# A change to a kernel

A Trainium2 kernel in raw Bass. Each change is traced through the code before it is run; then its result is given, and at the end why.

## The inputs

From the reference program:

~~~python
kernel_name = 'mk_gnn_resnorm_d4_gnn_r8_ea9a6d'
~~~

The reference program's inputs, by name, type and shape:

~~~text
x: float32 [12500, 128]
src: int32 [200000]
dst: int32 [200000]
edge_attr_50: float32 [200000, 50]
edge_weight: float32 [200000]
L0_gnn_W: float32 [128, 128]
L0_gnn_att_src: float32 [4, 32]
L0_gnn_att_dst: float32 [4, 32]
L0_gnn_bias: float32 [128]
L1_gnn_mlp_w0: float32 [128, 50]
L1_gnn_mlp_b0: float32 [128]
L1_gnn_mlp_w2: float32 [128, 128]
L1_gnn_mlp_b2: float32 [128]
L1_gnn_lin1_w: float32 [128, 128]
L1_gnn_lin2_w: float32 [128, 128]
L1_gnn_lin2_b: float32 [128]
L1_gnn_lin_w: float32 [128, 128]
L1_gnn_lin_b: float32 [128]
L2_gnn_W_proj: float32 [128, 128]
L2_gnn_a_src: float32 [1, 4, 32]
L2_gnn_a_tgt: float32 [1, 4, 32]
L2_gnn_bias: float32 [128]
L3_gnn_W1: float32 [128, 128]
L3_gnn_b1: float32 [128]
L3_gnn_W2: float32 [128, 64]
L3_gnn_b2: float32 [64]
L3_gnn_W3: float32 [64, 128]
L3_gnn_b3: float32 [128]
L3_gnn_W4: float32 [128, 128]
L3_gnn_b4: float32 [128]
~~~

## The kernel

This version passes the check below. Parts that the changes do not touch are left out, as marked.

~~~python
from contextlib import ExitStack
import concourse.bass as bass
from concourse import mybir
ALU = mybir.AluOpType
ACT = mybir.ActivationFunctionType
AX = mybir.AxisListType.X
F32 = mybir.dt.float32
BF16 = mybir.dt.bfloat16
I32 = mybir.dt.int32
RMAX = bass.bass_isa.ReduceOp.max
N_NODES, N_EDGES, D, NF, HID, HEADS = 12500, 200000, 128, 50, 64, 4
C = D // HEADS
LANES = 128
ET = -(-N_EDGES // LANES)
REAL_NT = -(-N_NODES // LANES)
NT = 100
DUMMY = REAL_NT
GS = 8
NB = 4
STEP_COLS = -(-(ET + REAL_NT - 1) // LANES)
STEPS = STEP_COLS * LANES
GROUPS = STEPS // GS
AW = 136
BIG = 1e30
SAFE_RANGE = 60.0
LN_EPS = 1e-5
LOG_1E16 = 36.841361487904734
NM_GROUPS = NT // 2
PASSES = [("attend", 133, 132), ("filter", 128, 128), ("attend", 132, 132),
          ("plain", 128, 128), ("plain", 64, 64), ("plain", 64, 64), ("plain", 128, 128)]
FIRST = {"attend": -1, "filter": -2, "plain": -1}
PRODUCTS = [("x", 128, 136, False), ("x", 128, 128, False), ("acc", 128, 128, False), ("acc", 128, 128, False),
            ("x", 128, 136, False), ("x", 128, 128, True), ("acc", 128, 64, True), ("acc", 64, 128, False),
            ("acc", 128, 128, True)]
W_OF = [0, 2, 3, 4, 1, 5, 6, 7, 8]
BIASES = ["L0_gnn_bias", "L1_gnn_lin2_b", "L1_gnn_lin_b", "L2_gnn_bias", "L3_gnn_b1", "L3_gnn_b2", "L3_gnn_b3", "L3_gnn_b4"]
PI = 3.141592653589793
EXP_AND_LN = 6
ROUND = 12582912.0
N_CONST = 16 + 9 + 2 + 8 + 4
BLOCKS = [(s, c) for s in range(3) for c in range(STEP_COLS)]
N_BLOCKS = -(-len(BLOCKS) // 4)
def build(nc, a, out, force_general=False, layers=4):
    with ExitStack() as ctx:
        def sb(name, shape, dt=F32):
            return ctx.enter_context(nc.sbuf_tensor(name, shape, dt))
        def sem(name):
            return ctx.enter_context(nc.semaphore(name))
        def dram(name, shape, dt=F32):
            return nc.dram_tensor(name, shape, dt).ap()
        tables = [dram(f"table{n}", [NT * LANES, w]) for n, w in enumerate([132, 128, 132, 128, 64, 64, 128])]
        plan_rows = dram("plan_rows", [2, ET])
        node_tile_dram = dram("node_tile_dram", [STEPS], I32)
        edge_tile_dram = dram("edge_tile_dram", [STEPS], I32)
        x = sb("x", [LANES, NT, D])
        acc = sb("acc", [LANES, NT, AW])
        rows = sb("rows", [LANES, NB, GS, AW])
        onehot = sb("onehot", [LANES, NB, GS, LANES])
        work = sb("work", [LANES, 5120])
        src_idx = sb("src_idx", [LANES, STEPS], I32)
        dst_loc = sb("dst_loc", [LANES, STEPS])
        edge_w = sb("edge_w", [LANES, STEPS])
        idx_buf = sb("idx_buf", [LANES, NB, GS], I32)
        node_tile = sb("node_tile", [1, STEPS], I32)
        edge_tile = sb("edge_tile", [1, STEPS], I32)
        adc = sb("adc", [LANES, NT, 2 * HEADS])
        weights = sb("weights", [LANES, 9, AW])
# ... lines 68 to 75 left out
        iota_i = sb("iota_i", [LANES, LANES], I32)
        iota_f = sb("iota_f", [LANES, LANES])
        part_i = sb("part_i", [LANES, STEP_COLS], I32)
        step_no = sb("step_no", [LANES, STEP_COLS])
# ... lines 80 to 102 left out
        ps_t = ctx.enter_context(nc.psum_tensor("ps_t", [LANES, 2, 512], F32))
        ps_a = ctx.enter_context(nc.psum_tensor("ps_a", [LANES, 2, 512], F32))
        ps_m = ctx.enter_context(nc.psum_tensor("ps_m", [LANES, 4, 512], F32))
# ... lines 106 to 162 left out
        idx_copied = sem("idx_copied")
        gathered = [sem(f"gathered{b}") for b in range(NB)]
        onehot_ready = sem("onehot_ready")
        turned = sem("turned")
        turned_kept = sem("turned_kept")
# ... lines 168 to 171 left out
        msg_ready = sem("msg_ready")
        part_ready = sem("part_ready")
        part_added = sem("part_added")
        pool_turn = sem("pool_turn")
# ... lines 176 to 178 left out
        ssp_ready = sem("ssp_ready")
        layer2_ready = sem("layer2_ready")
        layer2_used = sem("layer2_used")
        b2_made = sem("b2_made")
        b2_in = sem("b2_in")
# ... lines 184 to 194 left out
        edge_x = [work[0:NF, 3072 + 1024 * b:4096 + 1024 * b] for b in range(2)]
        flat = onehot[:, :, :, :].rearrange("p b k n -> p (b k n)")
        start_b, jump_b, cmp_b = flat[:, 0:ET], flat[:, ET:2 * ET], work[:, 0:ET]
        rows_flat = rows[:, :, :, :].rearrange("p b k n -> p (b k n)")
        dst_list, src_list, w_list = rows_flat[:, 0:STEPS], rows_flat[:, STEPS:2 * STEPS], flat[:, 0:STEPS]
        dst_list_f, src_list_f = flat[:, STEPS:2 * STEPS], work[:, 0:STEPS]
        acc_flat = acc[:, :, :].rearrange("p t w -> p (t w)")
        first_i, last_i, first_f, last_f, span_row, start_row, jump_row, ones_e = [
            acc_flat[0:1, n * ET:(n + 1) * ET] for n in range(8)]
        weights_t = [rows_flat[:, 2 * STEPS + LANES * n:2 * STEPS + LANES * (n + 1)] for n in range(2)]
        heads = lambda ap: ap.rearrange("p t (h c) -> p t h c", c=C)
        spread_heads = lambda ap, n: ap.unsqueeze(3).to_broadcast([LANES, n, HEADS, C])
        over_nodes = lambda ap, w: ap.unsqueeze(2).to_broadcast([LANES, NT, w])
        over_tiles = lambda n, w: bias[:, n, 0:w].unsqueeze(1).to_broadcast([LANES, NT, w])
        ATTEND = {0: 0, 2: 1}
        ssp_tmp = [f[:, 0:25 * D].rearrange("p (t f) -> p t f", f=D) for f in (rows_flat, flat)]
        block = ctx.enter_context(nc.Block())
        class Turn:
            def __init__(self, j, i=None, u=None):
                self.j, self.i, self.u = j, i, u
            def has(self, d):
                return self.i is not None or 0 <= self.j + d < GROUPS
            def g(self, d):
                return self.j + d
            def b(self, d, n=NB):
                return ((self.j if self.i is None else self.u) + d) % n
            def before(self, d, n=NB):
                return (self.j + d) // n if self.i is None else self.i * (NB // n) + (self.u + d) // n
        def over_groups(eng, body, first=-1):
            for j in range(first, 1):
                body(Turn(j))
            turns = (GROUPS - NB) // NB
            with eng.Fori(0, turns) as i:
                for u in range(1, 1 + NB):
                    body(Turn(i * NB + u, i, u))
            for j in range(1 + turns * NB, GROUPS + 1):
                body(Turn(j))
        def registers(engine, ap, top):
            return nc.values_load_multi_w_load_instructions(
                ap, engines=[engine], min_val=0, max_val=top,
                skip_runtime_bounds_check_because="the plan keeps it below that")[1]
        @block.sync
        def _(sp):
            with nc.allow_non_contiguous_dma("one element of each edge tile"):
                sp.dma_start(first_i.bitcast(I32), dst_rows[:, 0:1].rearrange("t e -> e t")).then_inc(ends_in, 16)
                sp.dma_start(last_i.bitcast(I32), dst_rows[:, LANES - 1:LANES].rearrange("t e -> e t")).then_inc(ends_in, 16)
            sp.dma_start(x[:, :, :], a["x"].rearrange("(t p) f -> p t f", p=LANES)).then_inc(x_in, 16)
            sp.wait_ge(zeroed, 1)
            n_const = 0
            def const(dst, src):
                nonlocal n_const
                n_const += 1
                sp.dma_start(dst, src).then_inc(consts_in, 16)
# ... lines 248 to 258 left out
            for n, name in enumerate(BIASES):
                w = a[name].shape[0]
                const(bias[:, n, 0:w], a[name].rearrange("(o f) -> o f", o=1).to_broadcast([LANES, w]))
            const(mlp_w0[:, :], a["L1_mlp_w0T"])
            const(mlp_w2[:, :], a["L1_mlp_w2T"])
# ... lines 264 to 269 left out
            sp.wait_ge(plan_out, 32)
            sp.dma_start(start_b, plan_rows[0:1, :].to_broadcast([LANES, ET])).then_inc(plan_in, 16)
            sp.dma_start(jump_b, plan_rows[1:2, :].to_broadcast([LANES, ET])).then_inc(plan_in, 16)
            sp.wait_ge(plan_ready, 1)
            with nc.allow_non_contiguous_dma("13 columns"):
# ... lines 275 to 279 left out
            def table(n):
                sp.wait_ge(table_made, n + 1)
                w = tables[n].shape[1]
                sp.dma_start(tables[n].rearrange("(t p) w -> p t w", p=LANES), acc[:, :, 0:w]).then_inc(table_out, 16)
            def edge_features(g, b):
                sp.wait_ge(layer1_ready, g * 2 + 2)
                tile = registers(mybir.EngineType.SP, edge_tile[0:1, bass.ds(g * GS, GS)], ET - 1)
                for k in range(GS):
                    sp.dma_start(edge_x[b][:, LANES * k:LANES * k + LANES],
                                 a["edge_attr_t"][bass.ds(tile[k], 1), :, :].rearrange("o f e -> (o f) e")
                                 ).then_inc(edge_in[b], 16)
            sp.wait_ge(tiles_in, 32)
# ... lines 292 to 308 left out
        def _(pool):
# ... lines 310 to 316 left out
            for c in range(STEP_COLS):
                for dst, src in ((dst_list.bitcast(I32), dst_rows), (src_list.bitcast(I32), src_rows), (w_list, w_rows)):
                    pool.indirect_dma_start(dst[:, LANES * c:LANES * (c + 1)], None, src,
                                            bass.IndirectOffsetOnAxis(step_edge_i[:, c:c + 1], 0)).then_inc(lists_in, 16)
            def general_shift(n):
                flagged = pool.value_load(flag[0:1, 0:1], min_val=0, max_val=1)
                with pool.If(flagged == 1):
                    with pool.Fori(0, STEPS) as s:
                        pool.wait_ge(gen_idx[n], s + 1)
                        pool.sem_inc(pool_turn, 1)
                        pool.indirect_dma_start(rows[:, 0, 0, 0:132], None, tables[2 * n],
                                                bass.IndirectOffsetOnAxis(idx_buf[:, 0, 0:1], 0)).then_inc(gen_in[n], 16)
                with pool.Else():
                    pool.nop()
                pool.nop()
            def gathers(n):
# ... lines 333 to 340 left out
                with pool.Fori(0, GROUPS // NB) as i:
                    for b in range(NB):
                        pool.wait_ge(idx_copied, n * GROUPS + i * NB + b + 1)
                        pool.sem_inc(pool_turn, 1)
                        for k in range(GS):
                            pool.indirect_dma_start(rows[:, b, k, 0:w], None, tables[n],
                                                    bass.IndirectOffsetOnAxis(idx_buf[:, b, k:k + 1], 0)
                                                    ).then_inc(gathered[b], 16)
            for n in range((0, 1, 2, 3, 7)[layers]):
                gathers(n)
# ... lines 351 to 354 left out
        def _(pe):
# ... lines 356 to 374 left out
            def product(m):
                _, k, w, _ = PRODUCTS[m]
                base = m * NM_GROUPS
                def turn(v, b):
                    pe.wait_ge(nm_copied, base + v + 1)
                    pe.wait_ge(nm_staged, base + v + 1)
                    for t in range(2):
                        mm = pe.transpose(ps_t[:, b, LANES * t:LANES * t + LANES],
                                          stage[b][:, LANES * t:LANES * t + LANES], ident[:, :])
                    mm.then_inc(nm_turned, 1)
                def multiply(v, b):
                    pe.wait_ge(nm_copied, base + v + 3)
                    pe.wait_ge(nm_kept, base + v + 1)
                    for t in range(2):
                        mm = pe.matmul(ps_a[:, b, w * t:w * t + w], xt[b][0:k, LANES * t:LANES * t + LANES],
                                       weights[0:k, W_OF[m], 0:w], start=True, stop=True)
                    mm.then_inc(nm_done, 1)
                turn(0, 0)
                with pe.Fori(0, NM_GROUPS // 2 - 1) as i:
                    for u in range(2):
                        turn(i * 2 + u + 1, (u + 1) % 2)
                        multiply(i * 2 + u, u)
                turn(NM_GROUPS - 1, 1)
                multiply(NM_GROUPS - 2, 0)
                multiply(NM_GROUPS - 1, 1)
            def general_shift(n):
                pe.wait_ge(flag_made, n + 1)
                flagged = pe.value_load(flag[0:1, 0:1], min_val=0, max_val=1)
                with pe.If(flagged == 1):
                    with pe.Fori(0, STEPS) as s:
                        pe.wait_ge(gen_made[n], s + 1)
                        for h in range(HEADS):
                            mm = pe.transpose(ps_t[:, 0, LANES * h:LANES * h + LANES], onehot[:, 0, 2 + h, :], ident[:, :])
                        mm.then_inc(gen_turned[n], 1)
                with pe.Else():
                    pe.nop()
                pe.nop()
            def sums(n):
                kind, w, _ = PASSES[n]
                def main(T):
                    g, b = T.g(-1), T.b(-1)
                    if kind != "attend":
                        pe.wait_ge(onehot_ready, n * GROUPS + g + 1)
                    if kind == "filter":
                        pe.wait_ge(layer2_used, g * 2 + 4)
                    elif kind == "plain":
                        pe.wait_ge(gathered[b], 16 * GS * (n * (GROUPS // NB) + T.before(-1) + 1))
                    else:
                        pe.wait_ge(msg_ready, ATTEND[n] * GROUPS + g + 1)
                    for k in range(GS):
                        pe.wait_ge(part_added, n * STEPS + g * GS + k + 1)
                        mm = pe.matmul(ps_m[:, k % 4, 0:w], onehot[:, b, k, :], rows[:, b, k, 0:w], start=True, stop=True)
                        mm.then_inc(part_ready, 1)
                def attend(T):
                    if T.has(1):
                        g, b, b2 = T.g(1), T.b(1), T.b(1, 2)
                        pe.wait_ge(onehot_ready, n * GROUPS + g + 1)
                        for q in range(2):
                            pe.wait_ge(turned_kept, ATTEND[n] * 2 * GROUPS + g * 2 + q + 1)
                            for k in range(4):
                                mm = pe.transpose(ps_t[:, q, LANES * k:LANES * k + LANES], onehot[:, b, 4 * q + k, :], ident[:, :])
                            mm.then_inc(turned, 1)
                    if T.has(-1):
                        main(T)
                    if T.has(1):
                        tile = registers(mybir.EngineType.PE, node_tile[0:1, bass.ds(g * GS, GS)], NT - 1)
                        pe.wait_ge(turned_kept, ATTEND[n] * 2 * GROUPS + g * 2 + 4)
                        pe.wait_ge(scored, ATTEND[n] * GROUPS + g + 1)
                        for k in range(GS):
                            mm = pe.matmul(ps_a[:, b2, 2 * HEADS * k:2 * HEADS * (k + 1)],
                                           onehot_t[b2][:, LANES * k:LANES * k + LANES],
                                           adc[:, bass.ds(tile[k], 1), :].rearrange("p o f -> p (o f)"), start=True, stop=True)
                        mm.then_inc(dst_ready, 1)
                def edge_filter(T):
                    if T.has(2):
                        g, b2 = T.g(2), T.b(2, 2)
                        pe.wait_ge(edge_in[b2], 16 * GS * (T.before(2, 2) + 1))
                        for q in range(2):
                            pe.wait_ge(act_chain, g * 8 + 2 * (q + 1))
                            mm = pe.matmul(ps_t[:, q, :], mlp_w0[:, :], edge_x[b2][:, 512 * q:512 * q + 512], start=True, stop=True)
                            mm.then_inc(layer1_ready, 1)
                    if T.has(-1):
                        main(T)
                    if T.has(1):
                        g, b2 = T.g(1), T.b(1, 2)
                        for q in range(2):
                            pe.wait_ge(layer2_used, g * 2 + q + 1)
                            pe.wait_ge(ssp_ready, g * 2 + q + 3)
                            for k in range(4):
                                dst = ps_a[:, q, LANES * k:LANES * k + LANES]
                                pe.matmul(dst, ones_three[:, :], b2_three[:, :], start=True, stop=False)
                                mm = pe.matmul(dst, ssp_r[b2][q][:, LANES * k:LANES * k + LANES], mlp_w2[:, :],
                                               start=False, stop=True)
                            mm.then_inc(layer2_ready, 1)
                def plain(T):
                    if T.has(-1):
                        main(T)
                over_groups(pe, {"attend": attend, "filter": edge_filter, "plain": plain}[kind], FIRST[kind])
            pe.wait_ge(mix_kept, 1)
            product(0)
            general_shift(0)
            sums(0)
            if layers > 1:
                product(1)
                pe.wait_ge(b2_in, 48)
                sums(1)
                product(2)
                product(3)
            if layers > 2:
                product(4)
                general_shift(1)
                sums(2)
            if layers > 3:
                product(5)
                sums(3)
                product(6)
                sums(4)
                sums(5)
                product(7)
# ... lines 494 to 496 left out
        def _(act):
# ... lines 498 to 500 left out
            act.wait_ge(phase_made, 1)
            act.activation(edge_w[:, :], edge_w[:, :], ACT.Sin, scale=PI).then_inc(sine_made, 1)
            def product(m):
                src = PRODUCTS[m][0]
                base = m * NM_GROUPS
                rows_of = x if src == "x" else acc
                def put(v, b):
                    act.wait_ge(nm_turned, base + v + 1)
                    act.copy(stage[b].rearrange("p (t f) -> p t f", t=2), rows_of[:, bass.ds(v * 2, 2), 0:D]).then_inc(nm_staged, 1)
                def copy(v, b):
                    act.wait_ge(nm_turned, base + v + 3)
                    act.wait_ge(nm_done, base + v + 1)
                    act.copy(xt[b], ps_t[:, b, 0:2 * LANES]).then_inc(nm_copied, 1)
                act.wait_ge(nm_from, m + 1)
                put(0, 0)
                with act.Fori(0, NM_GROUPS // 2 - 1) as i:
                    for u in range(2):
                        put(i * 2 + u + 1, (u + 1) % 2)
                        copy(i * 2 + u, u)
                put(NM_GROUPS - 1, 1)
                copy(NM_GROUPS - 2, 0)
                copy(NM_GROUPS - 1, 1)
            def indices(n, g, b):
                act.wait_ge(part_ready, n * STEPS + g * GS + GS)
                act.copy(idx_buf[:, b, :], src_idx[:, bass.ds(g * GS, GS)]).then_inc(idx_copied, 1)
            def ahead(n, T):
                if T.i is None and T.j < 0:
                    for g in range(3 if T.j == -1 else 0):
                        indices(n, g, g)
                elif T.has(3):
                    indices(n, T.g(3), T.b(3))
            def sums(n):
                def attend(T):
                    if T.has(1):
                        g, b2 = T.g(1), T.b(1, 2)
                        act.wait_ge(dst_ready, ATTEND[n] * GROUPS + g + 1)
                        for q in range(2):
                            act.wait_ge(turned, ATTEND[n] * 2 * GROUPS + g * 2 + q + 1)
                            act.copy(onehot_t[b2][:, 512 * q:512 * q + 512], ps_t[:, q, :]).then_inc(turned_kept, 1)
                    if T.has(0):
                        act.wait_ge(scored, ATTEND[n] * GROUPS + T.g(0) + 3)
                        act.activation(rows[:, T.b(0), :, D:D + HEADS], score[:, :, :], ACT.Exp).then_inc(exp_ready, 1)
                    ahead(n, T)
                def edge_filter(T):
                    ahead(n, T)
                    if T.has(2):
                        g, b2 = T.g(2), T.b(2, 2)
                        step = g * 8 + 8
                        for q in range(2):
                            act.wait_ge(layer1_ready, g * 2 + q + 5)
                            act.wait_ge(layer2_ready, g * 2 + q + 1)
                            act.activation(ssp_r[b2][q], ps_t[:, q, :], ACT.Relu, bias=mlp_b0[:, 0:1]).then_inc(act_chain, 1)
                            act.wait_ge(ssp_ready, g * 2 + q + 1)
                            act.activation(ssp_a[q], ps_t[:, q, :], ACT.Abs, bias=mlp_b0[:, 0:1]).then_inc(act_chain, 1)
                        for q in range(2):
                            act.wait_ge(act_chain, step + 2 * (q + 1))
                            act.activation(ssp_a[q], ssp_a[q], ACT.Exp, scale=-1.0).then_inc(act_chain, 1)
                        for q in range(2):
                            act.wait_ge(act_chain, step + 4 + q + 1)
                            act.activation(ssp_a[q], ssp_a[q], ACT.Ln, scale=0.5, bias=half_eps[:, 0:1]).then_inc(act_chain, 1)
                def plain(T):
                    ahead(n, T)
                kind = PASSES[n][0]
                over_groups(act, {"attend": attend, "filter": edge_filter, "plain": plain}[kind], FIRST[kind])
            def norm(l):
                act.wait_ge(centred, l + 1)
                act.activation(acc[:, :, 0:D], x[:, :, :], ACT.Square).then_inc(squared, 1)
                act.wait_ge(var_made, l + 1)
                act.activation(stat[:, :], stat[:, :], ACT.Sqrt).then_inc(root_made, 1)
            product(0)
            act.wait_ge(self_scored, 1)
            act.activation(acc[:, :, D:D + HEADS], node4[:, :, :], ACT.Exp).then_inc(self_exp, 1)
            sums(0)
            act.wait_ge(tanh_asked, 1)
            act.activation(acc[:, :, 0:D], acc[:, :, 0:D], ACT.Tanh).then_inc(tanh_done, 1)
            norm(0)
            if layers > 1:
                product(1)
                act.add_instruction(mybir.InstLoadActFuncSet(
                    name=nc.get_next_instruction_name(), act_func_set_id=EXP_AND_LN, ins=[], outs=[]))
                sums(1)
                product(2)
                act.wait_ge(ssp_asked, 1)
                for q in range(4):
                    if q >= 2:
# ... lines 586 to 613 left out
        def _(dve):
            counts = {}
            def link(ins, s=made):
                counts[s.name] = counts.get(s.name, 0) + 1
                ins.then_inc(s, 1)
                dve.wait_ge(s, counts[s.name])
            dve.sem_inc(part_added, 4)
            dve.sem_inc(nm_kept, 2)
            dve.sem_inc(scored, 2)
            dve.sem_inc(ssp_ready, 2)
            dve.sem_inc(layer2_used, 2)
            dve.memset(ones_three[:, :], 1.0)
            dve.memset(half_eps[:, :], 0.5)
            dve.memset(ones_e, 1.0)
            dve.wait_ge(iotas, 1)
            dve.tensor_copy(iota_f[:, :], iota_i[:, :])
            link(dve.tensor_copy(step_no[:, :], part_i[:, :]))
            link(dve.tensor_scalar(ident[:, :], iota_f[:, :], step_no[:, 0:1], None, ALU.is_equal), consts_made)
            dve.wait_ge(ends_in, 32)
            for i_row, f_row in ((first_i, first_f), (last_i, last_f)):
# ... lines 634 to 678 left out
            def product(m):
                _, _, w, scaled = PRODUCTS[m]
                base = m * NM_GROUPS
                with dve.Fori(0, NM_GROUPS // 2) as i:
                    for u in range(2):
                        dve.wait_ge(nm_done, base + i * 2 + u + 3)
                        v = i * 2 + u
                        src = ps_a[:, u, 0:2 * w].rearrange("p (t w) -> p t w", t=2)
                        dst = acc[:, bass.ds(v * 2, 2), 0:w]
                        if scaled:
                            ins = dve.tensor_tensor(dst, src, inv_root[:, bass.ds(v * 2, 2)].unsqueeze(2).to_broadcast([LANES, 2, w]), ALU.mult)
                        else:
                            ins = dve.tensor_copy(dst, src)
                        ins.then_inc(nm_kept, 1)
                dve.wait_ge(nm_kept, base + NM_GROUPS + 2)
            def table_ready(n):
                dve.drain().then_inc(table_made, 1)
                dve.wait_ge(table_out, 16 * (n + 1))
            def general_shift(n):
                with dve.Fori(0, STEPS) as s:
                    at = s * 8
                    dve.tensor_copy(idx_buf[:, 0, 0:1], src_idx[:, bass.ds(s, 1)]).then_inc(gen_idx[n], 1)
                    one, off = onehot[:, 0, 0, :], onehot[:, 0, 1, :]
                    dve.tensor_scalar(one, iota_f[:, :], dst_loc[:, bass.ds(s, 1)], None, ALU.is_equal).then_inc(gen_chain[n], 1)
                    dve.wait_ge(gen_chain[n], at + 1)
                    dve.tensor_scalar(off, one, BIG, -BIG, ALU.mult, ALU.add).then_inc(gen_chain[n], 1)
                    dve.wait_ge(gen_chain[n], at + 2)
                    dve.wait_ge(gen_in[n], s * 16 + 16)
                    for h in range(HEADS):
                        dve.scalar_tensor_tensor(onehot[:, 0, 2 + h, :], one, rows[:, 0, 0, D + h:D + h + 1], off,
                                                 ALU.mult, ALU.add).then_inc(gen_chain[n], 1)
                    dve.wait_ge(gen_chain[n], at + 6)
                    dve.sem_inc(gen_made[n], 1)
                    tile = registers(mybir.EngineType.DVE, node_tile[0:1, bass.ds(s, 1)], NT - 1)[0]
                    dve.wait_ge(gen_turned[n], s + 1)
                    dve.tensor_reduce(score[:, 0, :], ps_t[:, 0, :].rearrange("p (h e) -> p h e", h=HEADS), AX, ALU.max).then_inc(gen_chain[n], 1)
                    dve.wait_ge(gen_chain[n], at + 7)
                    shift = adc[:, bass.ds(tile, 1), HEADS:2 * HEADS].rearrange("p o h -> p (o h)")
                    dve.tensor_tensor(shift, shift, score[:, 0, :], ALU.max).then_inc(gen_chain[n], 1)
                    dve.wait_ge(gen_chain[n], at + 8)
            def shifts(n):
# ... lines 720 to 723 left out
                link(dve.tensor_reduce(extremes[:, HEADS:2 * HEADS], src_score.rearrange("p t h -> p h t"), AX, ALU.min))
                link(dve.tensor_scalar(extremes[:, HEADS:2 * HEADS], extremes[:, HEADS:2 * HEADS], -1.0, None, ALU.mult), extremes_made)
                dve.wait_ge(extremes_reduced, k + 1)
                link(dve.tensor_tensor(spread[:, :], extremes_all[:, 0:HEADS], extremes_all[:, HEADS:2 * HEADS], ALU.add))
                link(dve.tensor_reduce(flag_f[:, :], spread[:, :], AX, ALU.max))
                link(dve.tensor_scalar(flag_f[:, :], flag_f[:, :], -1.0 if force_general else SAFE_RANGE, None, ALU.is_gt))
                link(dve.tensor_copy(flag[:, :], flag_f[:, :]), flag_made)
                flagged = dve.value_load(flag[0:1, 0:1], min_val=0, max_val=1)
                shift = adc[:, :, HEADS:2 * HEADS]
                with dve.If(flagged == 1):
                    if n == 0:
                        dve.tensor_copy(shift, src_score).then_inc(shift_made, 1)
                    else:
                        dve.memset(shift, -BIG).then_inc(shift_made, 1)
                    dve.wait_ge(shift_made, k + 1)
                    general_shift(k)
                with dve.Else():
                    dve.tensor_copy(shift, extremes_all[:, 0:HEADS].unsqueeze(1).to_broadcast([LANES, NT, HEADS])).then_inc(shift_made, 1)
                dve.nop()
                dve.wait_ge(shift_made, k + 1)
                link(dve.tensor_tensor(node4[:, :, :], shift, adc[:, :, 0:HEADS], ALU.add))
                link(dve.scalar_tensor_tensor(shift, node4[:, :, :], 0.2, node4[:, :, :], ALU.mult, ALU.max))
            def sums(n):
                kind, _, w = PASSES[n]
                def one_hots(T):
                    if T.has(1):
                        g, b = T.g(1), T.b(1)
                        dve.wait_ge(part_ready, n * STEPS + g * GS + GS)
                        dve.tensor_tensor(onehot[:, b, :, :],
                                          iota_f[:, :].unsqueeze(1).to_broadcast([LANES, GS, LANES]),
                                          dst_loc[:, bass.ds(g * GS, GS)].unsqueeze(2).to_broadcast([LANES, GS, LANES]),
                                          ALU.is_equal).then_inc(onehot_ready, 1)
                def add_parts(T):
                    if T.has(-1):
                        g = T.g(-1)
                        tile = registers(mybir.EngineType.DVE, node_tile[0:1, bass.ds(g * GS, GS)], NT - 1)
                        for k in range(GS):
                            s = n * STEPS + g * GS + k
                            dve.wait_ge(part_ready, s + NB * GS + 1)
                            dve.wait_ge(part_added, s + 4)
                            dst = acc[:, bass.ds(tile[k], 1), 0:w_add].rearrange("p o f -> p (o f)")
                            dve.tensor_tensor(dst, dst, ps_m[:, k % 4, 0:w_add], ALU.add).then_inc(part_added, 1)
                w_add = PASSES[n][1]
                def attend(T):
                    one_hots(T)
                    if T.has(0):
                        g, b, b2 = T.g(0), T.b(0), T.b(0, 2)
                        at = (ATTEND[n] * GROUPS + g) * 5
                        dst_scores = ps_a[:, b2, 0:2 * HEADS * GS].rearrange("p (k w) -> p k w", w=2 * HEADS)
                        dve.wait_ge(gathered[b], 16 * GS * (n * (GROUPS // NB) + T.before(0) + 1))
                        dve.wait_ge(dst_ready, ATTEND[n] * GROUPS + g + 3)
                        dve.tensor_tensor(score2[:, :, :], rows[:, b, :, D:D + HEADS], dst_scores[:, :, 0:HEADS], ALU.add).then_inc(score_chain, 1)
                        dve.wait_ge(score_chain, at + 1)
                        dve.scalar_tensor_tensor(score3[:, :, :], score2[:, :, :], 0.2, score2[:, :, :], ALU.mult, ALU.max).then_inc(score_chain, 1)
                        dve.wait_ge(score_chain, at + 2)
                        dve.tensor_tensor(score2[:, :, :], score3[:, :, :], dst_scores[:, :, HEADS:2 * HEADS], ALU.subtract).then_inc(score_chain, 1)
                        if n == 2:
                            outside = edge_w[:, bass.ds(g * GS, GS)].unsqueeze(2).to_broadcast([LANES, GS, HEADS])
                            dve.tensor_tensor(score3[:, :, :], score3[:, :, :], outside, ALU.add).then_inc(score_chain, 1)
                            dve.wait_ge(score_chain, at + 4)
                            dve.tensor_tensor(best[:, :, :], best[:, :, :], score3[:, :, :], ALU.max).then_inc(score_chain, 1)
                            dve.wait_ge(score_chain, at + 5)
                        else:
                            dve.sem_inc(score_chain, 2)
                            dve.wait_ge(score_chain, at + 5)
                        dve.tensor_scalar(score[:, :, :], score2[:, :, :], 0.0, None, ALU.min).then_inc(scored, 1)
                    add_parts(T)
                    if T.has(0):
                        dve.wait_ge(exp_ready, ATTEND[n] * GROUPS + g + 1)
                        msg = rows[:, b, :, 0:D].rearrange("p k (h c) -> p k h c", c=C)
                        dve.tensor_tensor(msg, msg, spread_heads(rows[:, b, :, D:D + HEADS], GS), ALU.mult).then_inc(msg_ready, 1)
                def edge_filter(T):
                    if T.has(0):
                        g, b = T.g(0), T.b(0)
                        dve.wait_ge(gathered[b], 16 * GS * (n * (GROUPS // NB) + T.before(0) + 1))
                        for q in range(2):
                            dve.wait_ge(layer2_ready, g * 2 + q + 5)
                            for k in range(4 * q, 4 * q + 4):
                                row = rows[:, b, k, 0:D]
                                ins = dve.scalar_tensor_tensor(row, ps_a[:, q, LANES * (k % 4):LANES * (k % 4) + LANES],
                                                               edge_w[:, bass.ds(g * GS + k, 1)], row, ALU.mult, ALU.mult)
                            ins.then_inc(layer2_used, 1)
                    add_parts(T)
                    one_hots(T)
                    if T.has(2):
                        g, b2 = T.g(2), T.b(2, 2)
                        for q in range(2):
                            dve.wait_ge(act_chain, g * 8 + 8 + 6 + q + 1)
                            dve.tensor_tensor(ssp_r[b2][q], ssp_r[b2][q], ssp_a[q], ALU.add).then_inc(ssp_ready, 1)
                def plain(T):
                    one_hots(T)
                    add_parts(T)
                over_groups(dve, {"attend": attend, "filter": edge_filter, "plain": plain}[kind], FIRST[kind])
                dve.wait_ge(part_added, (n + 1) * STEPS + 4)
            def norm(l):
                link(dve.tensor_reduce(stat[:, :], x[:, :, :], AX, ALU.add))
                link(dve.tensor_scalar(stat[:, :], stat[:, :], 1.0 / D, None, ALU.mult))
                link(dve.tensor_tensor(x[:, :, :], x[:, :, :], over_nodes(stat[:, :], D), ALU.subtract), centred)
                dve.wait_ge(squared, l + 1)
                link(dve.tensor_reduce(stat[:, :], feats, AX, ALU.add))
                link(dve.tensor_scalar(stat[:, :], stat[:, :], 1.0 / D, LN_EPS, ALU.mult, ALU.add), var_made)
                dve.wait_ge(root_made, l + 1)
                link(dve.reciprocal(stat2[:, :], stat[:, :]))
                link(dve.tensor_tensor(x[:, :, :], x[:, :, :], over_nodes(stat2[:, :], D), ALU.mult))
            def ask_product(m):
                dve.drain().then_inc(nm_from, 1)
                product(m)
            def over_sums(denominator):
                link(dve.reciprocal(node4[:, :, :], denominator))
                link(dve.tensor_tensor(heads(feats), heads(feats), spread_heads(node4[:, :, :], NT), ALU.mult))
            dve.wait_ge(consts_in, 16 * N_CONST)
            for n in range(3):
                link(dve.tensor_copy(b2_parts[:, n, :], mlp_b2[:, :]))
                link(dve.tensor_tensor(mlp_b2[:, :], mlp_b2[:, :], b2_parts[:, n, :], ALU.subtract), made if n < 2 else b2_made)
# ... lines 838 to 843 left out
            link(dve.tensor_tensor(node4[:, :, :], self_score, adc[:, :, 0:HEADS], ALU.add))
            link(dve.scalar_tensor_tensor(node4b[:, :, :], node4[:, :, :], 0.2, node4[:, :, :], ALU.mult, ALU.max))
            link(dve.tensor_tensor(node4[:, :, :], node4b[:, :, :], adc[:, :, HEADS:2 * HEADS], ALU.subtract), self_scored)
            dve.wait_ge(self_exp, 1)
            dve.tensor_tensor(heads(feats), heads(feats), spread_heads(self_score, NT), ALU.mult)
            link(dve.memset(acc[:, :, D + HEADS:D + HEADS + 1], 1.0))
            sums(0)
            dve.tensor_copy(degree[:, :].unsqueeze(2), acc[:, :, D + HEADS:D + HEADS + 1])
            link(dve.tensor_scalar(node4b[:, :, :], self_score, 1e-16, None, ALU.add))
            over_sums(node4b[:, :, :])
            link(dve.tensor_tensor(feats, feats, over_tiles(0, D), ALU.add), tanh_asked)
# ... lines 855 to 871 left out
            if layers > 2:
                link(dve.tensor_scalar(work[:, 0:STEPS], dst_loc[:, :], -0.5, -BIG, ALU.is_lt, ALU.mult))
                link(dve.tensor_scalar(edge_w[:, :], dst_loc[:, :], LANES - 0.5, -BIG, ALU.is_gt, ALU.mult))
                link(dve.tensor_tensor(edge_w[:, :], edge_w[:, :], work[:, 0:STEPS], ALU.add))
                link(dve.memset(best[:, :, :], -BIG))
                ask_product(4)
# ... lines 878 to 882 left out
                dve.wait_ge(best_reduced, 1)
                link(dve.tensor_scalar(node4[:, :, :], adc[:, :, HEADS:2 * HEADS], best_all[:, 1:2], -1.0, ALU.subtract, ALU.mult))
                link(dve.tensor_scalar(node4[:, :, :], node4[:, :, :], -LOG_1E16, 85.0, ALU.add, ALU.min), guard_asked)
                dve.wait_ge(guard_exp, 1)
# ... lines 887 to 893 left out
                def rescale(w):
                    f = acc[:, :, 0:w]
                    link(dve.tensor_tensor(f, f, over_nodes(inv_root[:, :], w), ALU.mult))
                def add_bias(n, w):
                    f = acc[:, :, 0:w]
                    link(dve.tensor_tensor(f, f, over_tiles(n, w), ALU.add))
                def relu():
                    link(dve.tensor_scalar(feats, feats, 0.0, None, ALU.max))
# ... lines 902 to 930 left out
_OUT = (N_NODES, D)
def kernel(**inputs):
# ... lines 933 to 954 left out
    for name, v in lay.items():
        v = _np.ascontiguousarray(v)
        arrays[f"in_{name}_dram"] = v
        args[name] = nc.dram_tensor(f"in_{name}_dram", v.shape, _mybir.dt.from_np(v.dtype), kind="ExternalInput").ap()
    out = nc.dram_tensor("out_0_dram", _OUT, F32, kind="ExternalOutput").ap()
# ... lines 960 to 963 left out
~~~

## The check

Each version is built for the chip and then run in the instruction-level simulator with its race detector on. The run must end, and the outputs must be finite and agree with the reference within bounds. A version can fail by a data race, a semaphore race, a deadlock, NaN or inf, wrong values, a read of memory that it has not written, or a refusal by the build. The simulator fills memory that was never written with NaN and refuses most reads of bytes that still belong to an earlier tile.

## Change 1, to the kernel above

~~~diff
--- before.py
+++ after.py
@@ -28,7 +28,6 @@
 NM_GROUPS = NT // 2
 PASSES = [("attend", 133, 132), ("filter", 128, 128), ("attend", 132, 132),
           ("plain", 128, 128), ("plain", 64, 64), ("plain", 64, 64), ("plain", 128, 128)]
-FIRST = {"attend": -1, "filter": -2, "plain": -1}
 PRODUCTS = [("x", 128, 136, False), ("x", 128, 128, False), ("acc", 128, 128, False), ("acc", 128, 128, False),
             ("x", 128, 136, False), ("x", 128, 128, True), ("acc", 128, 64, True), ("acc", 64, 128, False),
             ("acc", 128, 128, True)]
@@ -220,8 +219,8 @@
                 return ((self.j if self.i is None else self.u) + d) % n
             def before(self, d, n=NB):
                 return (self.j + d) // n if self.i is None else self.i * (NB // n) + (self.u + d) // n
-        def over_groups(eng, body, first=-1):
-            for j in range(first, 1):
+        def over_groups(eng, body):
+            for j in range(-2, 1):
                 body(Turn(j))
             turns = (GROUPS - NB) // NB
             with eng.Fori(0, turns) as i:
@@ -469,7 +468,7 @@
                 def plain(T):
                     if T.has(-1):
                         main(T)
-                over_groups(pe, {"attend": attend, "filter": edge_filter, "plain": plain}[kind], FIRST[kind])
+                over_groups(pe, {"attend": attend, "filter": edge_filter, "plain": plain}[kind])
             pe.wait_ge(mix_kept, 1)
             product(0)
             general_shift(0)
@@ -542,7 +541,6 @@
                         act.activation(rows[:, T.b(0), :, D:D + HEADS], score[:, :, :], ACT.Exp).then_inc(exp_ready, 1)
                     ahead(n, T)
                 def edge_filter(T):
-                    ahead(n, T)
                     if T.has(2):
                         g, b2 = T.g(2), T.b(2, 2)
                         step = g * 8 + 8
@@ -558,10 +556,11 @@
                         for q in range(2):
                             act.wait_ge(act_chain, step + 4 + q + 1)
                             act.activation(ssp_a[q], ssp_a[q], ACT.Ln, scale=0.5, bias=half_eps[:, 0:1]).then_inc(act_chain, 1)
+                    ahead(n, T)
                 def plain(T):
                     ahead(n, T)
                 kind = PASSES[n][0]
-                over_groups(act, {"attend": attend, "filter": edge_filter, "plain": plain}[kind], FIRST[kind])
+                over_groups(act, {"attend": attend, "filter": edge_filter, "plain": plain}[kind])
             def norm(l):
                 act.wait_ge(centred, l + 1)
                 act.activation(acc[:, :, 0:D], x[:, :, :], ACT.Square).then_inc(squared, 1)
@@ -745,27 +744,28 @@
                 link(dve.scalar_tensor_tensor(shift, node4[:, :, :], 0.2, node4[:, :, :], ALU.mult, ALU.max))
             def sums(n):
                 kind, _, w = PASSES[n]
-                def one_hots(T):
-                    if T.has(1):
-                        g, b = T.g(1), T.b(1)
-                        dve.wait_ge(part_ready, n * STEPS + g * GS + GS)
-                        dve.tensor_tensor(onehot[:, b, :, :],
-                                          iota_f[:, :].unsqueeze(1).to_broadcast([LANES, GS, LANES]),
-                                          dst_loc[:, bass.ds(g * GS, GS)].unsqueeze(2).to_broadcast([LANES, GS, LANES]),
-                                          ALU.is_equal).then_inc(onehot_ready, 1)
-                def add_parts(T):
+                def one_hot(T, k):
+                    if T.has(2):
+                        g, b = T.g(2), T.b(2)
+                        if k == 0:
+                            dve.wait_ge(part_ready, n * STEPS + g * GS + GS)
+                        ins = dve.tensor_scalar(onehot[:, b, k, :], iota_f[:, :], dst_loc[:, bass.ds(g * GS + k, 1)], None, ALU.is_equal)
+                        if k == GS - 1:
+                            ins.then_inc(onehot_ready, 1)
+                def add_parts(T, between):
                     if T.has(-1):
                         g = T.g(-1)
                         tile = registers(mybir.EngineType.DVE, node_tile[0:1, bass.ds(g * GS, GS)], NT - 1)
-                        for k in range(GS):
+                    for k in range(GS):
+                        if T.has(-1):
                             s = n * STEPS + g * GS + k
                             dve.wait_ge(part_ready, s + NB * GS + 1)
                             dve.wait_ge(part_added, s + 4)
                             dst = acc[:, bass.ds(tile[k], 1), 0:w_add].rearrange("p o f -> p (o f)")
                             dve.tensor_tensor(dst, dst, ps_m[:, k % 4, 0:w_add], ALU.add).then_inc(part_added, 1)
+                        between(k)
                 w_add = PASSES[n][1]
                 def attend(T):
-                    one_hots(T)
                     if T.has(0):
                         g, b, b2 = T.g(0), T.b(0), T.b(0, 2)
                         at = (ATTEND[n] * GROUPS + g) * 5
@@ -787,33 +787,34 @@
                             dve.sem_inc(score_chain, 2)
                             dve.wait_ge(score_chain, at + 5)
                         dve.tensor_scalar(score[:, :, :], score2[:, :, :], 0.0, None, ALU.min).then_inc(scored, 1)
-                    add_parts(T)
+                    add_parts(T, lambda k: one_hot(T, k))
                     if T.has(0):
                         dve.wait_ge(exp_ready, ATTEND[n] * GROUPS + g + 1)
                         msg = rows[:, b, :, 0:D].rearrange("p k (h c) -> p k h c", c=C)
                         dve.tensor_tensor(msg, msg, spread_heads(rows[:, b, :, D:D + HEADS], GS), ALU.mult).then_inc(msg_ready, 1)
                 def edge_filter(T):
-                    if T.has(0):
-                        g, b = T.g(0), T.b(0)
-                        dve.wait_ge(gathered[b], 16 * GS * (n * (GROUPS // NB) + T.before(0) + 1))
-                        for q in range(2):
-                            dve.wait_ge(layer2_ready, g * 2 + q + 5)
-                            for k in range(4 * q, 4 * q + 4):
-                                row = rows[:, b, k, 0:D]
-                                ins = dve.scalar_tensor_tensor(row, ps_a[:, q, LANES * (k % 4):LANES * (k % 4) + LANES],
-                                                               edge_w[:, bass.ds(g * GS + k, 1)], row, ALU.mult, ALU.mult)
-                            ins.then_inc(layer2_used, 1)
-                    add_parts(T)
-                    one_hots(T)
+                    def message(k):
+                        if T.has(0):
+                            g, b, q = T.g(0), T.b(0), k // 4
+                            if k == 0:
+                                dve.wait_ge(gathered[b], 16 * GS * (n * (GROUPS // NB) + T.before(0) + 1))
+                            if k % 4 == 0:
+                                dve.wait_ge(layer2_ready, g * 2 + q + 5)
+                            row = rows[:, b, k, 0:D]
+                            ins = dve.scalar_tensor_tensor(row, ps_a[:, q, LANES * (k % 4):LANES * (k % 4) + LANES],
+                                                           edge_w[:, bass.ds(g * GS + k, 1)], row, ALU.mult, ALU.mult)
+                            if k % 4 == 3:
+                                ins.then_inc(layer2_used, 1)
+                        one_hot(T, k)
+                    add_parts(T, message)
                     if T.has(2):
                         g, b2 = T.g(2), T.b(2, 2)
                         for q in range(2):
                             dve.wait_ge(act_chain, g * 8 + 8 + 6 + q + 1)
                             dve.tensor_tensor(ssp_r[b2][q], ssp_r[b2][q], ssp_a[q], ALU.add).then_inc(ssp_ready, 1)
                 def plain(T):
-                    one_hots(T)
-                    add_parts(T)
-                over_groups(dve, {"attend": attend, "filter": edge_filter, "plain": plain}[kind], FIRST[kind])
+                    add_parts(T, lambda k: one_hot(T, k))
+                over_groups(dve, {"attend": attend, "filter": edge_filter, "plain": plain}[kind])
                 dve.wait_ge(part_added, (n + 1) * STEPS + 4)
             def norm(l):
                 link(dve.tensor_reduce(stat[:, :], x[:, :, :], AX, ALU.add))
~~~

### Trace

1. The hunks, in order.
 - `FIRST` is removed.
 - `over_groups` loses its `first` argument and always starts at j = -2.
 - The PE call site changes to match.
 - ACT `edge_filter`: `ahead(n, T)` moves from before the ssp work to after it (`idx_buf`, `idx_copied`, `part_ready`). The ACT call site changes.
 - DVE: `one_hots` (group j+1, one `tensor_tensor`) becomes `one_hot(T, k)` (group j+2, eight `tensor_scalar`), touching `onehot`, `dst_loc`, `onehot_ready`, `part_ready`.
 - `add_parts` takes `between` and calls it for all k.
 - `attend` and `plain` pass the one-hot as `between`; `edge_filter` passes `message`, which scales `rows` from `ps_a` and increments `layer2_used`.

2. Constants. ET = 1563, REAL_NT = 98, STEP_COLS = ceil(1660/128) = 13, STEPS = 1664, GROUPS = 208, turns = 51. Prologue j = -2, -1, 0; the Fori covers j = 1..204; the tail is 205..208. `has` always returns true in the Fori, so the top matters: g(2) = 206, and `g * GS + k` reaches 1655, below 1664. In the tail, j = 205 makes group 207; j = 206 gives 208 and is skipped. Prologue j = -2, -1, 0 makes groups 0, 1, 2. Each group is made exactly once. Slots: with j = 4i+u, `(u + 2) % 4` equals (j+2) % 4. This closes.

3. The extra turn j = -2 for attend and plain. PE: has(1) asks for -1 and has(-1) for -3, so both are false. ACT attend: has(1) and has(0) are false; `ahead` takes `range(0)` at -2 and `range(3)` at -1, so indices 0..2 are issued once. DVE: only group 0's one-hot. No counter moves twice.

4. Is slot (j+2) % 4 still being read when it is written? Its former holder is group j-2. The wait is `part_ready >= n*STEPS + (j+2)*8 + 8`. The add's wait `s + NB * GS + 1` shows a base of 32 in `part_ready` (the seeding line is not printed, but s = 0 requires 33 after one matmul). The wait therefore asks for 8(j-1) matmuls, i.e. groups 0..j-2 complete. Turn 0: 24, already met by 32. Turn 1: 32, met. Turn 2: 40, group 0 done, the old holder of slot 0. Turn 205: 1664, which is 1632 matmuls, groups 0..203 done; slot 207 % 4 = 3 was held by 203. The transposes of group j-2 precede its main matmuls on PE, and matmuls complete in program order per the Trainium skill's TensorE page. PE may meanwhile read slots j-1, j or j+1, and all differ from j+2 modulo 4. Closed by that wait.

5. Does the new wait block DVE? At `between(0)` of turn j the add of part 0 of group j-1 has already passed, needing a matmul later than all of group j-2's. So from turn 1 it never blocks on its own, and earlier turns are met by the base.

6. Is `onehot_ready` early? It is incremented only on k = 7's instruction, one per group, and PE waits for `n * GROUPS + g + 1`. The Trainium skill's PSUM page calls the VectorE queue strict FIFO and says attached updates fire on completion, so the eighth instruction's completion follows the seven earlier ones. PE has the same threshold per group; the total is still 208 per pass. Closed.

7. Operand legality. `tensor_scalar` with `iota_f`, a [128, 1] fp32 pointer `dst_loc[:, bass.ds(.., 1)]`, and `is_equal` is the same form `general_shift` issues. Values match the former broadcast compare. All operands are SBUF from partition 0, so the quadrant hang condition does not arise. `dst_loc` was read before at the start of each pass, so its producer is older.

8. Pass starts. Attend and plain began with a one-hot before too. The filter pass now writes group 0's slot before waiting for `act_chain`. The readers of `onehot` in pass 0 are its matmuls, and DVE left that pass through `part_added >= STEPS + 4`, every add following its matmul. The aliases of `flat` are the plan lists (older) and `ssp_tmp`, for the stage after pass 1. Nothing printed touches `onehot` in between; `weights_t` lies in `rows`.

9. Attend cycle check. DVE turn j waits for `dst_ready` of group j, from PE turn j-1, whose transposes need one-hot j, now made in DVE turn j-2. PE turn j-1 main (j-2) needs `msg_ready` from DVE turn j-2 and the first four-plus adds of DVE turn j-1. All point backward or to adds that the same PE matmuls feed in k order. No cycle.

10. Filter cycle check, turn t, the largest reorder. DVE: add k of t-1, message k of t, one-hot k of t+2.
 - Add k needs main (t-1) matmul k, which needs `layer2_used >= 2t+2`. The base is 2, so both halves of groups 0..t-1 suffice: DVE turn t-1.
 - PE turn t first does layer 1 of t+2, needing group t+1's Relu and Abs from ACT turn t-1.
 - Message 0 and 4 need `layer2_ready` of group t, from PE turn t-1, whose `layer2_used` wait 2t+q+1 is met by half q of group t-1, DVE turn t-1.
 - `gathered` for t comes from indices of ACT turn t-3 or the prologue.
 - PE layer 2 of t+1 waits for messages of t, after main (t-1), whose k = 7 needs adds through k = 3. DVE never waits for layer 2 of t+1 in turn t.
 No loop. `layer2_used` rises at k = 3 and k = 7, exactly two per group, after all reads of each bank of `ps_a`.

11. Does the moved `ahead` starve anything? ACT turn t: ssp of t+2 needs layer 1 of t+2 (PE turn t), layer 2 of t (PE t-1) and `ssp_ready` of t+1 (DVE t-1). At -1: ssp of group 1 needs `ssp_ready` 3+q, given by DVE turn -2, which has no message. Then indices 0..2 go out, and DVE turn 0's message finds `gathered` coming. At turn 0, group 3's index waits for 32 only. The ssp buffers keep their own waits (`layer2_ready`, `ssp_ready`), so none relied on `ahead`'s `part_ready` wait. `idx_buf` keeps its guard.

12. Banks and rows. The adds read `ps_m[k % 4]` under unchanged waits. Message t writes rows slot t % 4 while PE reads (t-1) % 4. The tile registers stay live across `between`; one or two more offsets at a time is modest. The SP feature loop and part of `gathers` are left out; a use of the dropped argument there cannot be judged.

13. Weighing. No fault was found. The riskiest new access is the one-hot write two groups ahead into slot (j+2) % 4; it is closed by `dve.wait_ge(part_ready, n * STEPS + g * GS + GS)`. The riskiest ordering is the interleaved filter turn, which has no cycle. The forecast is a pass.

Verdict before the run: it passes the check (chance of passing: 91 in 100).

### Result

The version passed the check.

## Why change 1 passed

A near version deadlocked:

~~~text
DeadlockException: Deadlock detected!
simulate(): machine quiescent with 6 timeline(s) still parked — deadlock:
  Core 0: PE waits for DVE, DVE waits for PE.
  The program has branches, so an instruction said to be still to come may never run.
  Core 0: PE is stuck at I-16353 (FusedRegOps, just before kernel.py:435): onehot_ready (Sem168) is 2 and must be >= 3. DVE I-7368 (TensorScalarPtr, kernel.py:753) would add 1, but comes 47 instructions after I-7214, where DVE is stuck; 53 more instructions would add to it.
[cut]
~~~

From that version to this one (the hunks that bear on the fault; 4 others are left out):

~~~diff
--- before.py
+++ after.py
@@ -221,6 +220,6 @@
             def before(self, d, n=NB):
                 return (self.j + d) // n if self.i is None else self.i * (NB // n) + (self.u + d) // n
-        def over_groups(eng, body, first=-1):
-            for j in range(first, 1):
+        def over_groups(eng, body):
+            for j in range(-2, 1):
                 body(Turn(j))
             turns = (GROUPS - NB) // NB
@@ -747,6 +746,6 @@
                 kind, _, w = PASSES[n]
                 def one_hot(T, k):
-                    if T.has(1):
-                        g, b = T.g(1), T.b(1)
+                    if T.has(2):
+                        g, b = T.g(2), T.b(2)
                         if k == 0:
                             dve.wait_ge(part_ready, n * STEPS + g * GS + GS)
~~~

The easiest place to break is the attend pass. In turn j, PE first runs `pe.wait_ge(onehot_ready, n * GROUPS + g + 1)` for group j+1 and its transposes, and only then `main(T)` for group j-1. DVE turn j now issues the one-hot instructions between the adds of group j-1, and each add needs a matmul of that `main(T)`.

`if T.has(2)` with `g, b = T.g(2), T.b(2)` keeps this safe: one-hot j+1 is made in DVE turn j-1, before those adds. Starting at `range(-2, 1)` makes group 0. Groups 0, 1 and 2 are then made in turns -2, -1 and 0, where `T.has(-1)` is false and no add can block.

The near version used `T.has(1)`. Its turns -1 and 0 gave `onehot_ready` the value 2. In turn 1 PE wanted 3 before `main(T)` of group 0. DVE was likely at the first add's `part_ready` wait, ahead of the `TensorScalarPtr` that would supply the third increment. The message names this pair: PE stuck at 2, and DVE's increment 47 instructions after I-7214.

The rule is from the code: an increment must not sit behind a wait that needs the waiter's later work. Slot reuse is held by the one-hot's own `part_ready` wait.

The trace in hindsight. The forecast was right. Step 9 decided it, with "one-hot j, now made in DVE turn j-2". It walked the `dst_ready` and `msg_ready` edges and the adds that PE's `main` waits for, though not the wait in front of `main`. The edge that broke the near version, adds of j-1 needing PE turn j's `main(T)` behind the wait for one-hot j+1, was left to "All point backward".

Step 11 is false in "group 3's index waits for 32 only": the filter pass has n = 1, so the threshold is 1664 + 32 = 1696, met once pass 0 is complete on the base of 32. Step 9's "first four-plus adds" is loose: with `part_added` seeded at 4, the last matmul of `main` needs exactly four adds of its own group. The other numbers recount correctly.

Steps 4 and 11 rest on the unprinted seed of `part_ready`, inferred from the add's wait; step 12 leaves the SP loop open. The pass settles for the simulator that the left-out lines fit; a chip is not run.

To carry over. When work that another engine awaits is interleaved between blocking adds, check whether that engine must receive it before issuing the matmuls those adds wait for; if so, it has to be made before those adds, here a turn earlier, with the prologue extended to match.
